# A change to a kernel

A Trainium2 kernel in raw Bass. Each change is traced through the code before it is run; then its result is given, and at the end why.

## The inputs

From the reference program:

~~~python
kernel_name = 'mk_seq_preln_d2_jaxref_r8_545c63'
~~~

The reference program's inputs, by name, type and shape:

~~~text
L0_attn_h_t: float32 [2, 1024, 128]
L0_attn_W_DQ: float32 [128, 32]
L0_attn_b_DQ: float32 [32]
L0_attn_W_UQ: float32 [32, 1024]
L0_attn_b_UQ: float32 [1024]
L0_attn_W_DKV: float32 [128, 32]
L0_attn_b_DKV: float32 [32]
L0_attn_W_UK: float32 [32, 1024]
L0_attn_b_UK: float32 [1024]
L0_attn_W_UV: float32 [32, 1024]
L0_attn_b_UV: float32 [1024]
L0_attn_W_QR: float32 [32, 256]
L0_attn_b_QR: float32 [256]
L0_attn_W_KR: float32 [128, 32]
L0_attn_b_KR: float32 [32]
L0_attn_W_O: float32 [1024, 128]
L0_attn_b_O: float32 [128]
L0_ffn_gate_w: float32 [8, 128]
L0_ffn_expert_gate: float32 [8, 352, 128]
L0_ffn_expert_up: float32 [8, 352, 128]
L0_ffn_expert_down: float32 [8, 128, 352]
L0_ffn_shared_gate: float32 [352, 128]
L0_ffn_shared_up: float32 [352, 128]
L0_ffn_shared_down: float32 [128, 352]
L1_attn_w_qkv: float32 [128, 384]
L1_attn_w_out: float32 [128, 128]
L1_ffn_Wr: float32 [128, 8]
L1_ffn_br: float32 [8]
L1_ffn_W1: float32 [8, 128, 128]
L1_ffn_b1: float32 [8, 128]
L1_ffn_W2: float32 [8, 128, 128]
L1_ffn_b2: float32 [8, 128]
~~~

## The kernel

This version passes the check below. Parts that the changes do not touch are left out, as marked.

~~~python
from contextlib import ExitStack
import numpy as np
import concourse.bass as bass
from concourse import mybir
ALU = mybir.AluOpType
ACT = mybir.ActivationFunctionType
AX_X = mybir.AxisListType.X
F32 = mybir.dt.float32
F32R = mybir.dt.float32r
BF16 = mybir.dt.bfloat16
I32 = mybir.dt.int32
P = 128
# ... lines 13 to 16 left out
TS = S // P
# ... lines 18 to 24 left out
HP = 2
U0 = B * H0 // HP
UH = H0 // HP
QH = S // CH
HQ = HP * QH
NPAIR = TS // 2
SCALE0 = 1.0 / float(DK + DR) ** 0.5
E0, F0 = 8, 352
NE = E0 + 1
FM = [128, 128, 96]
WCOLS = 2 * F0 + 3 * D
# ... lines 36 to 64 left out
CTX1_STOP = [[ST1[u][K1_SPLIT[u] - 1][1][-1][0], ST1[u][K1 - 1][1][-1][0]] for u in range(U1)]
DIAG1 = [[[(o, w) for j, o, w in parts if j >= c * TC] for c, parts in ST1[u]] for u in range(U1)]
DIAG1_UPTO = [[sum(map(len, DIAG1[u][:k + 1])) for k in range(K1)] for u in range(U1)]
NDIAG1 = DIAG1_UPTO[0][-1]
MX0_FIRST = [(h, j, c) for c in range(QH) for j in range(TS) for h in range(HP)]
MX0 = [(h, j, c) for c in range(QH) for h in range(HP) for j in range(TS)]
NMX0 = len(MX0)
def max_slots(u):
    here = [(0, 4), (1, 4), (2, 2), (3, 5), (4, 5)] if u else [(0, 5), (1, 4), (2, 4), (3, 5), (4, 5)]
    slots = [[] for _ in range(TS)]
    n = NMX0 - sum(w for _, w in here)
    for k, w in here:
        for i in range(w):
            slots[k].append((u + 1, n))
            n += 1
    assert n == NMX0
    for k, n, w in ((5, 0, 2), (6, 2, 5), (7, 7, 5)):
        slots[k] = [(u + 2, n + i) for i in range(w)]
    return [[p if p and p[0] < U0 else None for p in row] + [None] * (5 - len(row)) for row in slots]
MAX0_AHEAD = 9
SUMS_MOVE = U0 - 2
OUT_AT = {(U0 - 3, 2): 0, (U0 - 2, 2): 1}
# ... lines 87 to 93 stand in the diff
QUAD0_AT = 5
def maxima1(u):
    tiles = []
    for i0, c in ((0, 0), (TC, 1), (TC, 0)) if u == 0 else ((TC, 1), (TC, 0), (0, 0)):
        if c * TC == i0:
            parts = [((i0, 0, P), (i0 + 2, P, 3 * P)), ((i0 + 1, 0, 2 * P),), ((i0 + 3, 0, CH),)]
        else:
            parts = [((i, 0, CH),) for i in range(i0, i0 + TC)]
        tiles += [(r, c, p) for r in range(HG) for p in parts]
    return tiles
MX1 = [maxima1(u) for u in range(U1)]
MX1_FROM = [{(i0, c): [m[1] == c and m[2][0][0] // TC * TC == i0 for m in MX1[u]].index(True)
             for i0, c in ((TC, 1), (TC, 0), (0, 0))} for u in range(U1)]
MX1_END = [[sum(len(m[2]) for m in MX1[u][:s + 1]) for s in range(len(MX1[u]))] for u in range(U1)]
N_MX1, NMX1 = len(MX1[0]), MX1_END[0][-1]
MX1_SPLIT = [MX1_FROM[u][(0, 0) if half_of(u, 1) == 0 else (TC, 1)] for u in range(U1)]
def first_bank(s):
    if s < MX1_SPLIT[0]:
        return (6, 4, 5)[s % 3]
    return (0, 1, 6)[s % 3] if s < 32 else s % 2
BANK_BEFORE = [max([n for n in range(s) if first_bank(n) == first_bank(s)], default=None) for s in range(N_MX1)]
LAST_IN_CTX_BANK = max(s for s in range(N_MX1) if first_bank(s) == 6)
# ... lines 116 to 135 left out
EARLY_EXPERTS, LATE_EXPERTS = (0, 3, 6, 7), (1, 2, 4, 5)
# ... lines 137 to 150 left out
def build(nc, d, out):
    with ExitStack() as ctx:
# ... lines 153 to 204 left out
        w_hi, w_lo = (rounded[:, 0:E0 * 4 * F0].rearrange("p (e k n) -> p k e n", e=E0, k=2)[:, k] for k in range(2))
        x_hi = rounded[:, 2 * E0 * 2 * F0:2 * E0 * 2 * F0 + CH]
# ... lines 207 to 217 left out
        wm = sb("wm", [P, NE, WCOLS])
# ... lines 219 to 233 left out
        wqkv, wout = wm[:, 0, 0:3 * D], wm[:, 0, 3 * D:4 * D]
        cos, sin = (wm[:, 0, 4 * D + i * TS * DH:4 * D + (i + 1) * TS * DH].rearrange("p (t w) -> p t w", t=TS) for i in range(2))
        later = wm[:, 1, 0:CH]
        v_cur = [wm[:, 2, i * TS * HG * (DH + 1):(i + 1) * TS * HG * (DH + 1)].rearrange("p (t h w) -> p t h w", t=TS, h=HG)
# ... lines 238 to 247 left out
        zero = sb("zero", [P, 1])
        gelu_first = sb("gelu_first", [1, 1])
# ... lines 250 to 255 left out
        rt = wm[0:1, 3, 4 * D:4 * D + 6 * B * E1].rearrange("p (a b e) -> p a b e", a=6, b=B)
        rt64 = wm[0:1, 3, 0:2 * B * E1 * E1].rearrange("p (a b e j) -> p a b e j", a=2, b=B, e=E1)
# ... lines 258 to 260 left out
        experts1 = wm[:, 0:E1, WCOLS - W_EXP1:WCOLS]
        chosen = wm[:, 4:4 + B * TOPK, 0:W_EXP1].rearrange("p (b k) n -> p b k n", b=B)
        half_b2 = wm[:, E0, 0:B * D].rearrange("p (b n) -> p b n", b=B)
# ... lines 264 to 266 left out
        consts = sem("consts")
# ... lines 268 to 274 left out
        cq_copied, ctx_T, rden_ok, pair_add, quad_add, den_mm, bias_add = map(sem, ("rden_ok", "cq_copied", "ctx_T", "pair_add", "quad_add", "den_mm", "bias_add"))
# ... lines 276 to 279 left out
        st_mm, exp_done, pv_mm, ctx_out = map(sem, ("st_mm", "exp_done", "pv_mm", "ctx_out"))
# ... lines 281 to 292 left out
        w_early_ok, w_hi_ok, w_lo_ok = map(sem, ("w_early_ok", "w_hi_ok", "w_lo_ok"))
# ... lines 294 to 307 left out
        N_CONST = 3
# ... lines 309 to 355 left out
        def _(sp):
# ... lines 357 to 369 left out
            sp.dma_start(wm[:], d["wm"]).then_inc(wm_in, 16)
            sp.wait_ge(consts, N_CONST)
# ... lines 372 to 392 left out
            sp.wait_ge(w_lo_ok, E0)
# ... lines 394 to 411 left out
        def _(pool):
# ... lines 413 to 427 left out
            def second_norm_chunk(c):
                for t in range(c * TC, (c + 1) * TC):
                    nc.gpsimd.tensor_scalar(xn[:, t, :], x[:, t, :], mv[:, t, 0:1], lnv[:, 4, t:t + 1],
                                            ALU.subtract, ALU.mult).then_inc(ln_xn, 1)
            pool.wait_ge(cq_lo, 1)
            copy_cq(0, 0, 0)
            pool.wait_ge(cq_lo, 2)
            copy_cq(0, 0, 1)
            pool.wait_ge(ln_step, 10)
            for c in range(2, NCH):
                second_norm_chunk(c)
            nc.gpsimd.memset(zero[:], 0.0).then_inc(consts, 1)
            nc.gpsimd.memset(kstage[0][:].bitcast(F32), 0.0).then_inc(consts, 1)
            nc.gpsimd.memset(qstage[0][:].bitcast(F32), 0.0).then_inc(consts, 1)
            for hf in range(QH):
                copy_cq(1, 0, hf)
            def pair_adds(u, j):
                for i in range(HQ):
                    pool.wait_ge(exp_done, (u * TS + 2 * j + 1) * HQ + i + 1)
                    if i == 0 and u and j < 2:
                        pool.wait_ge(den_mm, DEN_UPTO[u - 1][j + 2])
                    if i == 0 and j == 3:
                        pool.wait_ge(den_mm, DEN_UPTO[u][1])
                    if j == 2:
                        pool.wait_ge(quad_add, u * HQ + i + 1)
# ... lines 453 to 458 stand in the diff
                for c in range(QH):
                    if c == 0:
                        pool.wait_ge(pair_add, ((u + 1) * NPAIR + 2) * HQ)
                    else:
                        pool.wait_ge(ctx_out, QH * u + c)
                    rows = half_rows(u, c)
                    nc.gpsimd.tensor_tensor(ctxT[rows, u // UH, u % UH // 2, c, :], cT[rows, 1, :], cT[rows, 0, :],
                                            ALU.mult).then_inc(ctx_out, 1)
                pool.wait_ge(ctx_out, QH * (u + 1))
            def low_max(u):
                pool.wait_ge(m_split, u * 2 + 1)
                pool.wait_ge(mx_neg_ok, u)
                nc.gpsimd.tensor_tensor(mstage[:, :, :, NZ + 1], mx_neg[:].rearrange("p (h t) -> p h t", h=HP),
                                        mstage[:, :, :, NZ].bitcast(F32), ALU.subtract).then_inc(m_split, 1)
            pool.wait_ge(prep_done, 6)
            pool.wait_ge(ln_xn, NT)
# ... lines 475 to 481 stand in the diff
                        low_max(u + 1)
                    if u == 0:
                        xc = x[:, j * TC:(j + 1) * TC, :]
                        nc.gpsimd.tensor_tensor(xc, xc, vo_bias[:].unsqueeze(1).broadcast_to([P, TC, D]),
                                                ALU.add).then_inc(bias_add, 1)
                    if u in (UH - 1, UH) and j < QH:
                        if j == 0:
                            pool.wait_ge(st_mm, u * TS * HQ)
                        copy_cq((u + 1) % 2, 1, j)
            def scatter(b):
                pool.wait_ge(slot_ok, b + 1)
                for k in range(TOPK):
                    for i in range(TS):
                        nc.gpsimd.indirect_dma_start(
                            xs[b], bass.IndirectOffsetOnAxis(ap=slot_i[:, b, k, i:i + 1], axis=0),
                            xn[:, b * TS + i, :], None).then_inc(scattered[b], 16)
            def gather(c, ts=range(TC)):
                b = c // QH
                if c % QH == 0:
                    for i in range(2):
                        pool.wait_ge(y_store[i], 16 * (b + 1) * NQ // 2)
                if c == 1:
# ... lines 504 to 520 left out
            pool.wait_ge(den_mm, DEN_END[U0 - 1])
# ... lines 522 to 524 left out
            none = zero[:].unsqueeze(2).unsqueeze(3).broadcast_to([P, TS, HG, DH])
# ... lines 526 to 533 left out
            def stage(u, n, dst, src, cols, ts=slice(0, TS), done=None):
# ... lines 535 to 547 left out
                nc.gpsimd.tensor_tensor(lo, raw, hi_a.bitcast(F32), ALU.subtract).then_inc(staged, 1)
# ... lines 549 to 567 left out
            def second_xn(c):
                pool.wait_ge(norm_step, (c + 1) * N_NORM)
                pool.wait_ge(norm_turn, c)
                for t in range(TC):
                    nc.gpsimd.tensor_scalar(xn[:, t, :], x[:, c * TC + t, :], mv[:, c % 2 * TC + t, 0:1],
                                            norm[:, c % 2, 3, t:t + 1], ALU.subtract, ALU.mult).then_inc(norm_xn, 1)
# ... lines 574 to 593 left out
            pool.wait_ge(consts, N_CONST)
# ... lines 595 to 667 left out
        def _(act):
# ... lines 669 to 709 left out
            def context_T(u):
                act.wait_ge(pv_mm, (u + 1) * TS)
                if u:
                    act.wait_ge(ctx_out, QH * u)
# ... lines 714 to 767 left out
            first_cq(1)
            half_ln_act(0, 1)
            first_kv(1)
            z_hi_copy(0, 0, 2)
            z_hi_copy(0, 0, 3)
            copy(identr[:], ident[:]).then_inc(identr_ok, 1)
            first_ckv(0)
            first_xnT(2)
            first_cq(2)
            first_xnT(3)
            first_kv(2)
            first_cq(3)
            first_kv(3)
            first_ckv(1)
            act.wait_ge(rows_fixed, N_ROWS)
            for k in range(2):
                z_hi_copy(1, 1, k)
            act.wait_ge(prep_mm, 3)
            copy(vo[:], ps[:, VO_BANK, :].rearrange("p (c g n) -> p c g n", c=QH, g=2)).then_inc(prep_done, 1)
            act.wait_ge(prep_mm, 4)
            copy(vo_bias[:], ps[:, VO_BIAS_BANK, 0:D]).then_inc(prep_done, 1)
            for k in range(4):
# ... lines 790 to 795 stand in the diff
                    act.wait_ge(wm_in, 16)
                    act.wait_ge(pv_mm, U0 * TS)
                copy(w_hi[:, e, :], wm[:, e, 0:2 * F0]).then_inc(w_hi_ok, 1)
            def shared_silu(c, fs=range(3)):
                for f in fs:
                    n, m = 3 * c + f, FM[f]
                    act.wait_ge(eg_mm, n + 1)
                    if n == 0:
                        act.wait_ge(pair_add, U0 * NPAIR * HQ)
# ... lines 805 to 815 stand in the diff
            def front_turned(c):
                act.wait_ge(norm_turn, c + 1)
                copy(front_xT[c], ps[:, FRONT_BANKS[c], :]).then_inc(norm_xT, 1)
            def front_qkv(c, t):
                i, b, bank = c % 2 * TC + t, c // 2, ps[:, FRONT_BANKS[c], :]
                act.wait_ge(qkv_mm, c * TC + (t + 1))
                copy(v1[:, i, b, :, 0:DH], bank[:, 2 * D:3 * D].rearrange("p (h w) -> p h w", w=DH)).then_inc(v_out, 1)
                copy(big[:, :, i, b, :], bank[:, 0:2 * D].rearrange("p (k n) -> p k n", k=2)).then_inc(qk_out, 1)
            def stack_queries(u, pp, n):
                act.wait_ge(stack_turn, u * 4 + (2 * n + 2))
                copy(queries1(u, half_of(u, n) * TC, TC), ps[:, TURN1_BANK, :]).then_inc(stacked, 1)
            def stack_keys(u, pp, n, r):
                act.wait_ge(stack_turn, u * 4 + (2 * n + 1))
                rows = slice(RS * r, RS * (r + 1))
                copy(key_piece(u, r, half_of(u, n))[rows], ps[rows, TURN1_BANK, :]).then_inc(stacked, 1)
            def block_x_hi(q):
                act.wait_ge(x_turn, q + 1)
                w = QUADS[q % NQ] * P
                copy(xs_hi[q % 2][:, 0:w], ps[:, XT_BANK, 0:w]).then_inc(xs_hi_ok, 1)
            def block_silu(n):
                act.wait_ge(bg_mm, n + 1)
                if n >= 2:
                    act.wait_ge(bh_done, n - 1)
                nc.scalar.activation(pt[:, n % 2, 0:F0], ps[:, n % 2, 0:F0], ACT.Silu).then_inc(bsilu, 1)
# ... lines 840 to 851 left out
            for i in range(N_ALL):
# ... lines 853 to 857 left out
                if c:
                    shared_silu(c, [0])
                block_h_T(i)
                if c == 3:
                    shared_silu(3, [1])
                if i and i != NB:
                    block_y(i - 1)
                if c == 2:
                    block_y(i)
                    shared_silu(2, [1])
                    block_x_hi(NQ)
                    shared_silu(2, [2])
# ... lines 870 to 943 left out
            def unit1(u, pp, s=True, t=True):
                for k in range(K1):
                    for g in range(2):
# ... lines 947 to 953 left out
                        elif k in STACK1_KEYS:
# ... lines 955 to 981 left out
            act.wait_ge(consts, N_CONST)
            copy(key_stack1[0][:, :, CH:S], zero[:].unsqueeze(2).broadcast_to([P, HG, CH])).then_inc(half_zero, 1)
            shared_silu(3, [2])
            nc.scalar.activation(gelu_first[:], zero[0:1, :], ACT.Exp)
# ... lines 986 to 995 left out
            nc.scalar.activation(gelu_first[:], zero[0:1, :], ACT.Gelu)
# ... lines 997 to 1011 left out
        def _(pe):
# ... lines 1013 to 1049 left out
            def make_z(u, k, before):
                h, c = k % HP, k // HP
                b, h0 = u // UH, u % UH * HP
# ... lines 1053 to 1058 left out
            def scores_max(u, n):
                h, j, c = (MX0_FIRST if u == 0 else MX0)[n]
                b, N = u // UH, u * NMX0 + n
                pe.wait_ge(z_lo, 4 * u + (HP * c + h + 1 if u else HP * (c + 1)))
                if c == 0 and (u == 0 and h == 0 or u == UH) and j % TC == 0:
# ... lines 1064 to 1068 left out
            def turn_max(u, k):
# ... lines 1070 to 1075 left out
                elif u:
# ... lines 1077 to 1081 left out
            def scores(u, pp, k, i):
                h, c = i // QH, i % QH
                n = (u * TS + k) * HQ + i
                if k == 0 and i == 0:
                    pe.wait_ge(m_rows, u * 4 + 4)
                    pe.wait_ge(cq_copied, QH * (2 * (u // UH) + min(u % UH, 1) + 1))
                if n >= 2:
                    pe.wait_ge(exp_done, n - 1)
                mm(ps[:, ST0_BANKS[i % 2], :], key_stack[pp][0:NZM, h, k * P:(k + 1) * P],
                   query_stack[pp][0:NZM, h, c * CH:(c + 1) * CH], start=True, stop=True).then_inc(st_mm, 1)
            def values(u, pp, k):
                if k == 0 and u:
                    pe.wait_ge(ctx_T, u)
                pe.wait_ge(exp_done, (u * TS + k + 1) * HQ)
                for i in range(HQ):
                    ins = mm(ps[ctx_rows(pp, i), CTX_BANK, :], ckv[:, k, u // UH, :], pt0(k, i), start=(k == 0), stop=(k == TS - 1))
                ins.then_inc(pv_mm, 1)
            def denominators(u, pp, j):
                first = 0 if u == U0 - 1 else 1
                if j == first and u:
                    pe.wait_ge(rden_ok, 4 * u)
                if j == 1 and u < U0 - 1:
                    pe.wait_ge(quad_add, (u + 1) * HQ)
                else:
                    pe.wait_ge(pair_add, (u * NPAIR + j + 1) * HQ)
                for i in range(HQ):
                    ins = mm(ps[ctx_rows(pp, i), DEN_BANK, :], ones[:, 0:DC], sums(u, j - first if j == first else j)[i],
                             start=(j == first), stop=(j == NPAIR - 1))
# ... lines 1110 to 1116 stand in the diff
                    pe.wait_ge(o_add, 1)
                for t in range(TC):
                    o = ps[:, OUT_BANKS[c], t * P:(t + 1) * P]
                    for g in range(2):
                        ins = mm(o, ctxT[:, b, g, cc, t * P:(t + 1) * P], vo[:, cc, g, :], start=(g == 0), stop=(g == 1))
                ins.then_inc(o_mm, 1)
            def second_turns(c):
                pe.wait_ge(ln_xn, NT + (c + 1) * TC)
                if c == 0:
                    pe.wait_ge(max_done, U0 * NMX0)
                if c == 2:
                    pe.wait_ge(ctx_T, U0)
                    pe.wait_ge(h_done, 2)
                if c == 3:
                    pe.wait_ge(slot_ok, 1)
                for t in range(TC):
                    ins = nc.tensor.transpose(ps[:, XNT1_BANKS[c], t * P:(t + 1) * P], xn[:, c * TC + t, :], ident[:])
                ins.then_inc(ln_turn, 1)
            def gate_logits(b, c):
                pe.wait_ge(ln_xT, NCH + 2 * b + (2 if b else c + 1))
                for t in range(c * TC, (c + 1) * TC):
                    ins = mm(ps[:, ROUTE_BANKS[b], 2 * P * b + t * E0:2 * P * b + (t + 1) * E0],
                             xnT[:, (b * TS + t) * P:(b * TS + t + 1) * P], gw[:], start=True, stop=True)
                ins.then_inc(gate_mm, 1)
            def expert_counts(b):
                pe.wait_ge(chosen_in, b + 1)
                o, m = 2 * P * b + TS * E0, chosen0[:, b, :]
                mm(ps[:, ROUTE_BANKS[b], o:o + TS * E0], prefix[:, 0, :], m, start=True, stop=False)
                for t in range(1, TS):
                    mm(ps[:, ROUTE_BANKS[b], o + t * E0:o + TS * E0], prefix[:, 1, :], m[:, 0:(TS - t) * E0], start=False,
                       stop=(t == TS - 1))
                o += TS * E0
                for t in range(TS):
                    ins = mm(ps[:, ROUTE_BANKS[b], o:o + E0], prefix[:, 1, :], m[:, t * E0:(t + 1) * E0], start=(t == 0),
                             stop=(t == TS - 1))
                ins.then_inc(count_mm, 1)
            def unit0(u, pp):
                slots = max_slots(u)
                def piece(k, n):
                    if slots[k][n]:
                        scores_max(*slots[k][n])
                def turn(k, end):
                    if u + 1 < U0 and (k, end) in TURN0_AT:
                        turn_max(u + 1, TURN0_AT[k, end])
                for k in range(TS):
# ... lines 1162 to 1175 stand in the diff
                    for i in range(2, HQ):
                        scores(u, pp, k, i)
                        piece(k, i)
                    piece(k, 4)
                    if k in Z0_AT:
                        du, n = Z0_AT[k]
                        if u + du < U0:
                            make_z(u + du, n, None if n == 2 else 4 * (u + du) + n)
                    turn(k, 1)
                    if (u, k) in OUT_AT:
                        o_mms(OUT_AT[u, k])
                    if u == U0 - 1 and k == 1:
                        second_turns(0)
                        second_turns(1)
                    if u == U0 - 1 and k in (2, 3):
# ... lines 1191 to 1198 stand in the diff
                ins = mm(ps[0:65, PREP_BANKS[g], r * NZ:(r + 1) * NZ], uk[:, h, :], uq[:, h, :], start=True, stop=True)
                if r == 3:
                    ins.then_inc(prep_mm, 1)
            pe.wait_ge(proj_in, 16 * PROJ_LOADS)
            first_turns(0)
            pe.wait_ge(fixed, N_FIXED)
            first_cq(0)
            first_kv(0)
            first_turns(1)
            pe.wait_ge(prep_done, 4)
            pe.wait_ge(rows_fixed, N_ROWS_FIRST)
            first_z(0)
            first_z(1)
            first_cq(1)
            for n in range(NMX0):
                scores_max(0, n)
                if n == 2:
                    first_kv(1)
                if n == 4:
                    first_z(2)
                if n == 6:
                    first_z(3)
# ... lines 1221 to 1248 left out
            pe.wait_ge(consts, N_CONST)
# ... lines 1250 to 1268 left out
            def shared_up(c, fs=range(3)):
                for f in fs:
                    n, m = 3 * c + f, FM[f]
                    if n >= 2:
                        pe.wait_ge(h_done, n - 1)
                    if n == 1:
                        pe.wait_ge(ctx_T, U0)
                    if n == 3:
                        pe.wait_ge(rden_ok, 4 * U0)
                    for bank, w0, done in ((gate_bank(n), 0, eg_mm), (up_bank(n), F0, eu_mm)):
                        mm(ps[0:m, bank, :], wm[:, E0, w0 + f * P:w0 + f * P + m], xnT[:, c * CH:(c + 1) * CH],
                           start=True, stop=True).then_inc(done, 1)
            def shared_down(c, ts=range(TC)):
                pe.wait_ge(h_done, 3 * c + 3)
                if c < 2:
                    pe.wait_ge(o_add, 3 + c)
                elif c == 2:
                    pe.wait_ge(slot_ok, B)
                else:
                    pe.wait_ge(h_done, 3 * c + 2)
                for t in ts:
                    for f in range(3):
                        m = FM[f]
                        ins = mm(ps[:, DOWN_BANKS[c], t * P:(t + 1) * P], hidden_pt(3 * c + f)[0:m, t * P:(t + 1) * P],
                                 wm[0:m, E0, 2 * F0 + f * D:2 * F0 + (f + 1) * D], start=(f == 0), stop=(f == 2))
# ... lines 1294 to 1304 stand in the diff
            second_turns(3)
            shared_down(1)
            gate_logits(1, 0)
            gate_logits(1, 1)
            def front_turn(c):
                pe.wait_ge(norm_xn, c * TC + TC)
                if c == 0:
                    pe.wait_ge(moe_add, B + 1)
                if c == 1:
                    pe.wait_ge(qk_out, c * TC)
                for t in range(TC):
                    ins = nc.tensor.transpose(ps[:, FRONT_BANKS[c], t * P:(t + 1) * P], xn[:, t, :], ident[:])
                ins.then_inc(norm_turn, 1)
            def front_qkv(c, t):
                if t == 0:
                    pe.wait_ge(norm_xT, c + 1)
                else:
                    pe.wait_ge(qk_out, c * TC + t)
                mm(ps[:, FRONT_BANKS[c], 0:3 * D], front_xT[c][:, t * P:(t + 1) * P], wqkv,
                   start=True, stop=True).then_inc(qkv_mm, 1)
            def block_x_turns(q):
                pe.wait_ge(x_load[q % 2], 16 * (q // 2 + 1))
# ... lines 1327 to 1331 left out
            def turn_stack(u, pp, n, before):
# ... lines 1333 to 1335 left out
                elif n < 2:
# ... lines 1337 to 1343 left out
            def block_up(n):
# ... lines 1345 to 1350 left out
                for bank, w0, done in ((n % 2, 0, bg_mm), (2 + n % 2, F0, bu_mm)):
                    o = ps[:, bank, 0:F0]
                    whi, wlo = (w[:, bass.ds(e, 1), w0:w0 + F0].rearrange("p o n -> p (o n)") for w in (w_hi, w_lo))
# ... lines 1354 to 1364 left out
            def block_down(n):
                pe.wait_ge(bh_T, n + 1)
                for f in range(3):
                    m = FM[f]
                    wd = wm[0:m, bass.ds(expert_of[n], 1), 2 * F0 + f * D:2 * F0 + (f + 1) * D].rearrange("p o n -> p (o n)")
# ... lines 1370 to 1372 left out
            def scores_max1(u, pp, s):
# ... lines 1374 to 1390 left out
                elif s >= 2:
                    pe.wait_ge(max1_done, u * NMX1 + MX1_END[u][s - 2])
                elif u:
# ... lines 1394 to 1401 left out
            pe.wait_ge(w_lo_ok, E0)
            pe.wait_ge(block_ok, 1)
            block_up(0)
            for i in range(N_ALL):
# ... lines 1406 to 1412 left out
                if c:
                    shared_up(c, [0])
                block_h_turns(i)
                if c == 3:
                    shared_up(3, [1])
                if i and i != NB:
                    block_down(i - 1)
                if c == 2:
                    block_down(i)
                    shared_up(2, [1])
                    block_x_turns(NQ)
                    shared_up(2, [2])
# ... lines 1425 to 1427 left out
                if i == COUNTS_AT:
                    expert_counts(1)
# ... lines 1430 to 1501 left out
            def maxima_piece(u, pp, s, k, r):
                for n in range(first_slot(u, HG * k + r), first_slot(u, HG * k + r + 1)):
                    if n < N_MX1:
                        scores_max1(u, pp, n)
                    elif s:
# ... lines 1507 to 1588 left out
            def unit1(u, pp, s=True, t=True):
                for k in range(K1):
                    for r in range(HG):
# ... lines 1592 to 1597 left out
                        elif k == 0 and s:
# ... lines 1599 to 1626 left out
            shared_up(3, [2])
# ... lines 1628 to 1667 left out
        def _(dve):
            v = nc.vector
            def norm_chunk(c):
                for t in range(c * TC, (c + 1) * TC):
                    v.tensor_scalar(xn[:, t, :], x[:, t, :], mv[:, t, 0:1], lnv[:, 4, t:t + 1],
                                    ALU.subtract, ALU.mult).then_inc(ln_xn, 1)
# ... lines 1674 to 1722 left out
            def first_cq_lo(c):
                cols, bank = slice(c * CH, (c + 1) * CH), CQ_BANKS[c]
                dve.wait_ge(cq_hi, c + 1)
                v.scalar_tensor_tensor(out=cq[DC:2 * DC, cols], in0=ps[DC:2 * DC, bank, :], scalar=bdq[DC:2 * DC, 0:1],
                                       in1=cq[DC:2 * DC, cols].bitcast(F32), op0=ALU.add,
                                       op1=ALU.subtract).then_inc(cq_lo, 1)
            def z_lo_part(u, pp, k):
# ... lines 1730 to 1733 left out
                v.tensor_tensor(key_stack[pp][rows, h, cols], ps[rows, z_bank(u, k), :],
                                key_stack[pp][rows, h, cols].bitcast(F32), ALU.subtract).then_inc(z_lo, 1)
# ... lines 1736 to 1740 left out
            def split_max(u):
# ... lines 1742 to 1745 left out
                if u:
                    return
                dve.wait_ge(mx_ok, u + 1)
                m = mx[pp][:, 0:n].rearrange("p (h t) -> p h t", h=HP)
                v.tensor_scalar(mstage[:, :, :, NZ], m, -1.0, None, ALU.mult).then_inc(m_split, 1)
                dve.wait_ge(m_split, u * 2 + 1)
                v.scalar_tensor_tensor(out=mstage[:, :, :, NZ + 1], in0=m, scalar=-1.0,
                                       in1=mstage[:, :, :, NZ].bitcast(F32), op0=ALU.mult,
                                       op1=ALU.subtract).then_inc(m_split, 1)
            def context_rden(u, q):
                if q == 0:
                    dve.wait_ge(den_mm, DEN_END[u])
                    if u:
                        dve.wait_ge(ctx_out, QH * u)
                cols = slice(q * P, (q + 1) * P)
                v.reciprocal(cT[:, 0, cols], ps[:, DEN_BANK, cols]).then_inc(rden_ok, 1)
            def quad_sum(u, i):
                dve.wait_ge(pair_add, (u * NPAIR + 1) * HQ + i + 1)
                v.tensor_tensor(sums(u, 0)[i], sums(u, 0)[i], sums(u, 1)[i], ALU.add).then_inc(quad_add, 1)
            def last_sums(j):
                u = U0 - 1
                for i in range(HQ):
                    dve.wait_ge(exp_done, (u * TS + 2 * j + 1) * HQ + i + 1)
                    if i == 0:
                        dve.wait_ge(pair_add, (u * NPAIR + j) * HQ)
                        dve.wait_ge(den_mm, DEN_UPTO[u][j - 2])
                    v.tensor_tensor(sums(u, j)[i], pt0(0, i), pt0(1, i), ALU.add).then_inc(pair_add, 1)
            def last_context(u):
                for q in range(4):
                    context_rden(u, q)
                dve.wait_ge(rden_ok, 4 * (u + 1))
                dve.wait_ge(ctx_T, u + 1)
                for c in range(QH):
                    rows = half_rows(u, c)
                    v.tensor_tensor(ctxT[rows, u // UH, u % UH // 2, c, :], cT[rows, 1, :], cT[rows, 0, :],
                                    ALU.mult).then_inc(ctx_out, 1)
            def add_output1(c):
                dve.wait_ge(o_mm, c + 1)
                if c == 0:
                    dve.wait_ge(bias_add, NCH)
                xc = x[:, c * TC:(c + 1) * TC, :].rearrange("p t n -> p (t n)")
                v.tensor_tensor(xc, ps[:, OUT_BANKS[c], :], xc, ALU.add).then_inc(o_add, 1)
                dve.wait_ge(o_add, c + 1)
            def second_stats(t0, t1):
                for t in range(t0, t1):
                    v.bn_stats(stats[:, t, :], x[:, t, :]).then_inc(ln_stats, 1)
                for t in range(t0, t1):
                    dve.wait_ge(ln_stats, NT + t + 1)
                    v.bn_aggr(mv[:, t, :], stats[:, t, :]).then_inc(ln_aggr, 1)
            def unit0(u):
                slots = max_slots(u)
                def pieces(k, *ns):
                    for n in ns:
                        if slots[k][n]:
                            maximum(*slots[k][n])
                def z_lo_at(k):
                    du, n = Z0_AT[k]
# ... lines 1803 to 1810 stand in the diff
                pieces(0, 2, 3, 4)
                pieces(1, 0, 1, 2, 3, 4)
                rden(0)
                z_lo_at(1)
                rden(1)
                pieces(2, 0)
                rden(2)
                pieces(2, 1, 2, 3, 4)
                rden(3)
                if (u, 2) in OUT_AT:
                    add_output1(OUT_AT[u, 2])
                pieces(3, 0, 1, 2, 3, 4)
                z_lo_at(3)
                pieces(4, 0, 1, 2, 3, 4)
                if u + 1 < U0:
                    split_max(u + 1)
                z_lo_at(4)
                for k in range(5, TS):
                    pieces(k, 0, 1)
                    if u < U0 - 1 and k == QUAD0_AT:
                        quad_sum(u, 0)
                        quad_sum(u, 1)
# ... lines 1833 to 1838 left out
                if u == U0 - 2:
# ... lines 1840 to 1842 left out
                    dve.wait_ge(den_mm, DEN_END[SUMS_MOVE - 1])
# ... lines 1844 to 1861 left out
                if n == 1:
                    first_cq_lo(1)
                if n == 3:
                    half_rstd(0, 1)
                if n == 8:
                    z_lo_part(0, 0, 2)
                if n == 10:
                    z_lo_part(0, 0, 3)
                if n == 15:
                    first_cq_lo(2)
                if n == 19:
                    first_cq_lo(3)
                if n == 27:
                    z_lo_part(1, 1, 0)
                if n == 30:
                    z_lo_part(1, 1, 1)
            split_max(0)
            for n in range(MAX0_AHEAD):
                maximum(1, n)
            def early_weights():
                dve.wait_ge(wm_in, 16)
                dve.wait_ge(st_mm, (U0 - 1) * TS * HQ)
                dve.wait_ge(m_turn, 4 * U0)
# ... lines 1885 to 1893 stand in the diff
                if u == U0 - 1:
                    early_weights()
                unit0(u)
            gs = Steps(gate_step)
            def over(a, n):
                return a.unsqueeze(2).broadcast_to([P, TS, n])
            def probabilities(b):
                ts = slice(b * TS, (b + 1) * TS)
                logits = ps[:, ROUTE_BANKS[b], 2 * P * b:2 * P * b + TS * E0].rearrange("p (t e) -> p t e", e=E0)
                dve.wait_ge(gate_mm, QH * (b + 1))
                n = gs.mark(v.tensor_reduce(g1[:, 0, ts], logits, AX_X, ALU.max))
                dve.wait_ge(gate_step, n)
                v.tensor_tensor(g8[:, 0, ts], logits, over(g1[:, 0, ts], E0), ALU.subtract).then_inc(gate_sub, 1)
            def probabilities_normed(b):
                ts = slice(b * TS, (b + 1) * TS)
                dve.wait_ge(gate_exp, b + 1)
                n = gs.mark(v.tensor_reduce(g1[:, 1, ts], g8[:, 1, ts], AX_X, ALU.add))
                dve.wait_ge(gate_step, n)
                n = gs.mark(v.reciprocal(g1[:, 2, ts], g1[:, 1, ts]))
                dve.wait_ge(gate_step, n)
                n = gs.mark(v.tensor_tensor(g8[:, 2, ts], g8[:, 1, ts], over(g1[:, 2, ts], E0), ALU.mult))
                dve.wait_ge(gate_step, n)
# ... lines 1916 to 1995 left out
                n = gs.mark(v.tensor_reduce(g1[:, 1, ts], share[:, ts, :], AX_X, ALU.add))
                dve.wait_ge(gate_step, n)
                n = gs.mark(v.tensor_scalar(g1[:, 2, ts], g1[:, 1, ts], 1e-20, None, ALU.add))
                dve.wait_ge(gate_step, n)
                n = gs.mark(v.reciprocal(g1[:, 3, ts], g1[:, 2, ts]))
                dve.wait_ge(gate_step, n)
                gs.mark(v.tensor_tensor(share[:, ts, :], share[:, ts, :], over(g1[:, 3, ts], TOPK), ALU.mult))
            def shared_hidden(c, f):
                n, m = 3 * c + f, FM[f]
                dve.wait_ge(silu_done, n + 1)
                dve.wait_ge(eu_mm, n + 1)
                v.tensor_tensor(hidden_pt(n)[0:m], ps[0:m, up_bank(n), :], silu_pt(n)[0:m], ALU.mult).then_inc(h_done, 1)
            def shared_add(c):
                dve.wait_ge(ed_mm, c + 1)
                xc = x[:, c * TC:(c + 1) * TC, :].rearrange("p t n -> p (t n)")
                v.tensor_tensor(xc, ps[:, DOWN_BANKS[c], :], xc, ALU.add).then_inc(moe_add, 1)
            dve.wait_ge(w0_in, 16 * W0_LOADS)
            probabilities(0)
            probabilities_normed(0)
            ranks(0, 0)
            last_sums(2)
            ranks(0, 1)
# ... lines 2018 to 2025 stand in the diff
                low_weights(e)
            for c in range(2, NCH):
                add_output1(c)
                second_stats(c * TC, (c + 1) * TC)
                shared_hidden(0 if c == 2 else 1, 2 if c == 2 else 0)
            half_var(1, 1)
            quick_estimate(1)
            shared_hidden(1, 1)
            quick_newton(1)
            shared_hidden(1, 2)
            quick_newton(1)
            quick_newton(1)
            dve.wait_ge(half_step, hs.n)
            norm_chunk(2)
            norm_chunk(3)
            shared_add(0)
            shared_add(1)
            probabilities(1)
            def mix(c, k, t):
                if k == 0 and t == 0:
                    dve.wait_ge(gathered_in[c], 16 * TC * TOPK)
                    dve.wait_ge(moe_add, NCH if c >= 2 else B)
# ... lines 2048 to 2054 left out
            def norm_op(c, n):
# ... lines 2056 to 2064 left out
                elif n == TC:
                    v.tensor_copy(tmp, stats[:, t0:t0 + TC, 0]).then_inc(norm_step, 1)
                elif n < m:
                    t = t0 + n - TC - 1
                    v.bn_aggr(mv[:, t, :], stats[:, t, :]).then_inc(norm_step, 1)
                elif n == m:
                    v.tensor_scalar(var, mv[:, t0:t0 + TC, 1], EPS, None, ALU.add).then_inc(norm_step, 1)
                elif n == m + 1:
                    v.tensor_scalar(neg, var, -0.5, None, ALU.mult).then_inc(norm_step, 1)
                elif n == m + 2:
                    v.tensor_scalar(bits, var.bitcast(I32), 1, None, ALU.logical_shift_right).then_inc(norm_step, 1)
                elif n == m + 3:
                    v.tensor_scalar(r.bitcast(I32), bits, -1.0, float(0x5F3759DF), ALU.mult, ALU.add).then_inc(norm_step, 1)
                elif (n - m - 4) % 3 == 0:
                    v.tensor_tensor(tmp, r, r, ALU.mult).then_inc(norm_step, 1)
                elif (n - m - 4) % 3 == 1:
# ... lines 2081 to 2093 left out
            def second_front(c, n):
                if n < TOPK * TC:
                    mix(c, n // TC, n % TC)
                elif n < TOPK * TC + N_NORM:
                    norm_op(c, n - TOPK * TC)
            def front_xn(c):
# ... lines 2100 to 2104 left out
                for t in range(TC):
                    v.tensor_scalar(xn[:, t, :], x[:, c * TC + t, :], mv[:, c * TC + t, 0:1], norm[:, c, 3, t:t + 1],
                                    ALU.subtract, ALU.mult).then_inc(norm_xn, 1)
# ... lines 2108 to 2119 left out
            def block_x_lo(q):
                dve.wait_ge(xs_hi_ok, q + 1)
                w = QUADS[q % NQ] * P
                v.tensor_tensor(xs_lo[q % 2][:, 0:w], ps[:, XT_BANK, 0:w], xs_hi[q % 2][:, 0:w].bitcast(F32),
                                ALU.subtract).then_inc(xs_lo_ok, 1)
            def block_hidden(n):
                dve.wait_ge(bsilu, n + 1)
                dve.wait_ge(bu_mm, n + 1)
                v.tensor_tensor(pt[:, 2 + n % 2, 0:F0], ps[:, 2 + n % 2, 0:F0], pt[:, n % 2, 0:F0],
# ... lines 2129 to 2188 left out
            def split_max1(u, pp, n):
# ... lines 2190 to 2200 left out
                v.scalar_tensor_tensor(out=lo, in0=m, scalar=-1.0, in1=hi.bitcast(F32), op0=ALU.mult,
                                       op1=ALU.subtract).then_inc(m1_split, 1)
# ... lines 2203 to 2219 left out
            def unit1(u, pp, s):
                for k in range(K1):
                    for r in range(HG):
                        for n in range(first_slot(u, HG * k + r), first_slot(u, HG * k + r + 1)):
# ... lines 2224 to 2227 left out
                            elif s:
# ... lines 2229 to 2254 left out
            def last_norm(c):
# ... lines 2256 to 2272 left out
                for t in range(c * TC, (c + 1) * TC):
                    v.tensor_scalar(xn[:, t, :], x[:, t, :], mv[:, t, 0:1], lnv[:, 4, t:t + 1],
                                    ALU.subtract, ALU.mult).then_inc(last_xn, 1)
# ... lines 2276 to 2326 left out
def lay_out(i):
# ... lines 2328 to 2339 left out
    dnp[:, :F0] = dn
    dnp = dnp.reshape(NE, 3, P, D).transpose(2, 0, 1, 3).reshape(P, NE, 3 * D)
    wm = np.concatenate([up.transpose(2, 0, 1), uu.transpose(2, 0, 1), dnp], 2)
# ... lines 2343 to 2350 left out
    out = {
# ... lines 2352 to 2367 left out
        "gw": a["L0_ffn_gate_w"].T, "tri": tri, "wm": wm,
# ... lines 2369 to 2385 left out
~~~

## The check

Each version is built for the chip and then run in the instruction-level simulator with its race detector on. The run must end, and the outputs must be finite and agree with the reference within bounds. A version can fail by a data race, a semaphore race, a deadlock, NaN or inf, wrong values, a read of memory that it has not written, or a refusal by the build. The simulator fills memory that was never written with NaN and refuses most reads of bytes that still belong to an earlier tile.

## Change 1, to the kernel above

~~~diff
--- before.py
+++ after.py
@@ -87,7 +87,7 @@
 Z0_FIRST = 2
 Z0_AT = {1: (1, 3), 3: (2, 0), 4: (2, 1)}
 TURN0_AT = {(5, 1): 0, (6, 0): 1, (6, 1): 2, (7, 0): 3}
-DEN0_AT = [{3: 0, 5: 1, 7: 2} if u == U0 - 1 else {6: 1, 7: 2} for u in range(U0)]
+DEN0_AT = [{3: 0, 5: 1, 7: 2} if u == U0 - 1 else {7: 1} for u in range(U0)]
 N_DEN = [NPAIR if u == U0 - 1 else NPAIR - 1 for u in range(U0)]
 DEN_END = [sum(N_DEN[:u + 1]) for u in range(U0)]
 DEN_UPTO = [[DEN_END[u] - NPAIR + j + 1 for j in range(NPAIR)] for u in range(U0)]
@@ -453,6 +453,11 @@
                     if i == 0 and u == SUMS_MOVE and j == 0:
                         pool.wait_ge(z_mm, 4 * U0)
                     nc.gpsimd.tensor_tensor(sums(u, j)[i], pt0(0, i), pt0(1, i), ALU.add).then_inc(pair_add, 1)
+            def early_low_weights():
+                for n, e in enumerate(EARLY_EXPERTS):
+                    pool.wait_ge(w_early_ok, n + 1)
+                    nc.gpsimd.tensor_tensor(w_lo[:, e, :], wm[:, e, 0:2 * F0], w_hi[:, e, :].bitcast(F32),
+                                            ALU.subtract).then_inc(w_lo_ok, 1)
             def contexts_out(u):
                 pool.wait_ge(rden_ok, 4 * (u + 1))
                 pool.wait_ge(ctx_T, u + 1)
@@ -475,7 +480,10 @@
             pool.wait_ge(ln_turn, NCH)
             for u in range(U0):
                 for j in range(NPAIR if u + 1 < U0 else 2):
-                    pair_adds(u, j)
+                    if u + 1 < U0:
+                        pair_adds(u, j)
+                    elif j == 0:
+                        early_low_weights()
                     if u and j == 1:
                         contexts_out(u - 1)
                     if j == 1 and u + 1 < U0:
@@ -790,6 +798,8 @@
                 max_rows(0, k)
             for u in range(U0):
                 unit0(u, u % 2)
+            act.wait_ge(consts, N_CONST)
+            nc.scalar.activation(gelu_first[:], zero[0:1, :], ACT.Silu)
             context_T(U0 - 1)
             def hi_weights(e):
                 if e == LATE_EXPERTS[0]:
@@ -805,11 +815,10 @@
                     if n >= 2:
                         act.wait_ge(h_done, n - 1)
                     nc.scalar.activation(silu_pt(n)[0:m], ps[0:m, gate_bank(n), :], ACT.Silu).then_inc(silu_done, 1)
-            for e in LATE_EXPERTS[0:3]:
+            shared_silu(0, range(2))
+            for e in LATE_EXPERTS:
                 hi_weights(e)
-            shared_silu(0)
-            for e in LATE_EXPERTS[3:]:
-                hi_weights(e)
+            shared_silu(0, range(2, 3))
             shared_silu(1)
             second_xnT(2)
             second_xnT(3)
@@ -1110,7 +1119,7 @@
                 ins.then_inc(den_mm, 1)
             def o_mms(c):
                 b, cc = c // QH, c % QH
-                pe.wait_ge(ctx_out, QH * UH * (b + 1))
+                pe.wait_ge(ctx_out, QH * UH * (b + 1) - (1 if c == QH else 0))
                 if c < 2:
                     pe.wait_ge(z_lo, 4 * (U0 - 1 + c))
                 if c == 1:
@@ -1162,14 +1171,16 @@
                     for i in range(2):
                         scores(u, pp, k, i)
                         piece(k, i)
+                        if u == U0 - 1 and k == TS - 1 and i == 1:
+                            expert_counts(0)
                         if k == i == 0 and u + 1 < U0:
                             make_z(u + 1, Z0_FIRST, None)
                     if k:
                         values(u, pp, k - 1)
                     elif u:
                         values(u - 1, 1 - pp, TS - 1)
-                    if k == 1 and u:
-                        denominators(u - 1, 1 - pp, NPAIR - 1)
+                    if k < 2 and u:
+                        denominators(u - 1, 1 - pp, NPAIR - 2 + k)
                     if k in DEN0_AT[u]:
                         denominators(u, pp, DEN0_AT[u][k])
                     turn(k, 0)
@@ -1191,8 +1202,6 @@
                         if k == 2:
                             pe.wait_ge(w0_in, 16 * W0_LOADS)
                         gate_logits(0, k - 2)
-                    if u == U0 - 1 and k == 6:
-                        expert_counts(0)
             pe.wait_ge(zmap_in, 16 * ZMAP_LOADS)
             for h in range(H0):
                 g, r = h // 4, h % 4
@@ -1294,11 +1303,11 @@
                 if TC - 1 in ts:
                     ins.then_inc(ed_mm, 1)
             pe.wait_ge(wm_in, 16)
+            denominators(U0 - 1, 1, NPAIR - 1)
             shared_up(0, range(2))
-            denominators(U0 - 1, 1, NPAIR - 1)
-            shared_up(0, range(2, 3))
             for c in range(2, NCH):
                 o_mms(c)
+            shared_up(0, range(2, 3))
             shared_up(1)
             shared_down(0)
             second_turns(2)
@@ -1803,8 +1812,12 @@
                     if u + du < U0:
                         z_lo_part(u + du, (u + du) % 2, n)
                 def rden(q):
+                    if u == U0 - 1 and q == 0:
+                        last_sums(0)
                     if u:
                         context_rden(u - 1, q)
+                    if u == U0 - 1 and q == 3:
+                        last_sums(1)
                 pieces(0, 0, 1)
                 if u + 1 < U0:
                     z_lo_part(u + 1, 1 - u % 2, Z0_FIRST)
@@ -1885,9 +1898,6 @@
                 dve.wait_ge(cq_copied, 4 * QH)
                 for n, e in enumerate(EARLY_EXPERTS):
                     v.tensor_copy(w_hi[:, e, :], wm[:, e, 0:2 * F0]).then_inc(w_early_ok, 1)
-                for n, e in enumerate(EARLY_EXPERTS):
-                    dve.wait_ge(w_early_ok, n + 1)
-                    low_weights(e)
             def low_weights(e):
                 v.tensor_tensor(w_lo[:, e, :], wm[:, e, 0:2 * F0], w_hi[:, e, :].bitcast(F32), ALU.subtract).then_inc(w_lo_ok, 1)
             for u in range(U0):
@@ -2018,8 +2028,8 @@
             slots(0)
             last_sums(3)
             block_experts(0)
+            last_context(U0 - 1)
             shared_hidden(0, 0)
-            last_context(U0 - 1)
             shared_hidden(0, 1)
             for n, e in enumerate(LATE_EXPERTS):
                 dve.wait_ge(w_hi_ok, n + 1)
~~~

### Trace

1. The hunks, in order:
 - `DEN0_AT`: units before the last use `{7: 1}` in place of `{6: 1, 7: 2}` (DEN_BANK, `den_mm`).
 - Pool gains `early_low_weights` (`w_lo`, `w_early_ok`, `w_lo_ok`).
 - In the Pool unit loop, the last unit no longer runs `pair_adds`. At j == 0 it runs `early_low_weights`.
 - ACT: a Silu on `gelu_first` is added after the units.
 - ACT: the order of `shared_silu(0, …)` and `hi_weights` changes.
 - PE `o_mms`: the `ctx_out` wait drops by one when c == QH.
 - PE `unit0`: `expert_counts(0)` moves from after k = 6 to inside k = 7. `denominators(u-1, …, NPAIR-2+k)` runs at k = 0 and 1.
 - PE after the units: the last `denominators` now precedes `shared_up(0, range(2))`, and the third up-projection follows `o_mms`.
 - DVE `rden`: the last unit runs `last_sums(0)` before q = 0 and `last_sums(1)` after q = 3.
 - DVE `early_weights` loses its low-part loop.
 - DVE: `last_context` moves ahead of `shared_hidden(0, 0)`.

2. Constants. `max_slots` fills `slots[7]` of `range(TS)`, and `{7: 2}` is a k of the last unit with NPAIR-1 = 3 issued later. So TS = 8 and NPAIR = 4. `HP = 2`. The four-way uses (`4 * u` in `z_lo`, `for i in range(2, HQ)` after `range(2)`) agree with QH = 2 and HQ = 4. Write u = U0-1 = L. `N_DEN[L]` = 4 and the others are 3.

3. Denominator order for units before the last. At k = 7, `denominators(u, pp, 1)` starts the group (first = 1). In the next unit j = 2 runs at k = 0 and j = 3 at k = 1. That is three increments, matching `N_DEN` = 3. Could Pool deadlock at pair 3? It waits `den_mm >= DEN_UPTO[u][1]` = DEN_END[u]-2, the first group of the unit, issued at k = 7. That group waits `quad_add >= (u+1)*HQ`, met by quad sums that need only pair 1. PE issues it after scores k = 7, i = 0, 1, and those need only earlier exps. No cycle is printed.

4. Reuse of `sums` across units. Pool's pair 0 of unit u+1 waits `DEN_UPTO[u][2]` = DEN_END[u]-1, met at k = 0. Pair 1 waits `DEN_UPTO[u][3]` = DEN_END[u], met at k = 1. PE's scores up to k = 1, i = 1 precede the second. Whether ACT's exp into `pt0` waits on Pool is in left-out lines, but pair 0 needs exps of k = 1, which come after both k = 0 steps in PE order. This part closes on the printed waits.

5. Pair sums of the last unit: who increments `pair_add`? Pool now takes `if u + 1 < U0: pair_adds(u, j)`, so its last contribution ends at L*NPAIR*HQ = 16L. The next increments must come from DVE `last_sums(0)`, called in `rden(0)` of unit L.

6. What does `last_sums(0)` wait for? Its body is printed whole and the diff does not alter it. For i = 0, j = 0:
 - `exp_done >= (8L + 1)*4 + 1`: the first exp of k = 1. PE issues these scores with nothing of `last_sums` in front, so this can be met.
 - `pair_add >= (L*4 + 0)*4` = 16L: met by Pool after unit L-1.
 - `den_mm >= DEN_UPTO[u][j - 2]`, with j - 2 = -2.

 Python takes index -2 of a four-entry list as index 2. `DEN_UPTO[L][2]` = DEN_END[L] - 4 + 2 + 1 = DEN_END[L] - 1. The former calls `last_sums(2)` and `last_sums(3)` gave indices 0 and 1, so the negative index is new.

7. Who can bring `den_mm` to DEN_END[L]-1? DEN_END[L-1] = DEN_END[L]-4 after unit L-1's three groups (j = 2 and 3 at k = 0 and 1 of unit L). Three more groups are needed: `denominators(L, …)` for j = 0, 1, 2, placed at k = 3, 5, 7 by `{3: 0, 5: 1, 7: 2}`.

8. Can the first of those run? With first = 0 in unit L, at k = 3 it waits `rden_ok >= 4*L` and then `pair_add >= (L*4 + 0 + 1)*4` = 16L+4.
 - `pair_add` stands at 16L, and its only next increment is the `v.tensor_tensor(sums(u, j)[i], …)` of `last_sums(0)`, behind the wait of step 6.
 - `rden_ok` also falls short. `context_rden(L-1, q)` stands behind `last_sums(0)` on the DVE queue, so `rden_ok` stays at 4(L-1).

 DVE waits for three PE groups, and PE's first of them waits for DVE. This is a cycle in two ways.

9. Could another engine release it? Pool in unit L runs `early_low_weights`, then at j = 1 `contexts_out(L-1)`, which waits `rden_ok >= 4*L`, and so it stalls too. ACT increments neither `pair_add` nor `den_mm` in any printed line. The names are `pair_add` in Pool and DVE, and `den_mm` only in PE `denominators`. PE issues in program order, so the later group cannot pass k = 3. Even past this, `last_sums(1)` would wait index -1, DEN_END[L], a group PE issues after the unit.

10. Remaining places, briefly.
 - `early_low_weights`: Pool reads `w_hi[:, e]` after `w_early_ok >= n+1`, and DVE's copies in `early_weights` come behind `wm_in`, `st_mm`, `m_turn` and `cq_copied`. The removed DVE loop's data order is carried by that wait. All operands are SBUF, legal for GpSimd. `w_lo_ok` still totals 4 + 4.
 - `zero` is read by ACT after `consts >= 3`.
 - `expert_counts(0)` at k = 7, and the `o_mms` wait lowered by one at c = QH, are reached only after k = 3 of unit L, so they cannot be met first.

11. Does a race come earlier? Before unit L only the `DEN0_AT` move acts. Its DEN_BANK group still starts after `rden_ok >= 4u` and its reads of `sums` follow `quad_add` or `pair_add`. In unit L, Pool's early low parts run before the stall, ordered by `w_early_ok`. Their overlap with aliased regions of `rounded` rests on left-out lines, but the DVE waits ahead of the copies are those that preceded the old low parts.

12. Weighing. The negative index makes DVE wait for `den_mm` = DEN_END[L]-1 before the first pair sum of the last unit, while PE's first denominator group there needs that pair sum. It holds on every schedule and no other engine can break it. The forecast is a deadlock in the last attention unit of layer 0, with DVE, PE and Pool stalled. A race on hidden aliasing is a remote alternative.

Verdict before the run: it deadlocks (chance of passing: 2 in 100).

### Result

The version deadlocked.

~~~text
DeadlockException: Deadlock detected!
simulate(): machine quiescent with 14 timeline(s) still parked — deadlock:
  Core 0: DVE waits for PE, PE waits for ACT, ACT waits for DVE.
  Core 0: DVE is stuck at I-12151 (TensorTensor, kernel.py:1781): den_mm (Sem140) is 21 and must be >= 24. PE I-5395 (Matmult, kernel.py:1117) would add 1, but comes 17 instructions after I-5372, where PE is stuck; 3 more instructions would add to it.
  Core 0: PE is stuck at I-5372 (Matmult, kernel.py:1099): exp_done (Sem158) is 232 and must be >= 233. ACT I-2007 (Activation, kernel.py:717) would add 1, but ACT is stuck at it; 23 more instructions would add to it.
  Core 0: ACT is stuck at I-2007 (Activation, kernel.py:717): pair_add (Sem138) is 1
~~~

## Trying a fix

Step 6 of the trace found this: I-12151 is `last_sums(0)` behind index -2, so DVE wants `den_mm` 24 at 21. PE and ACT stall one step earlier than step 8 puts it, at k = 2. `last_sums(1)` has the same slip, index -1.

~~~diff
--- before.py
+++ after.py
@@ -1778,5 +1778,5 @@
                     if i == 0:
                         dve.wait_ge(pair_add, (u * NPAIR + j) * HQ)
-                        dve.wait_ge(den_mm, DEN_UPTO[u][j - 2])
+                        dve.wait_ge(den_mm, DEN_UPTO[u][0] + j - 2)
                     v.tensor_tensor(sums(u, j)[i], pt0(0, i), pt0(1, i), ALU.add).then_inc(pair_add, 1)
             def last_context(u):
~~~

The waits become 20, 21, 22 and 23 for j = 0 to 3. The first two equal Pool's former `DEN_UPTO[u - 1][j + 2]`, and both groups are issued by k = 1; the last two are unchanged. Pair 0 then frees ACT, and pair 1 needs only group 0 at k = 3. The risk is what the deadlock hid: bank reuse by the moved `shared_up` and `o_mms`, whose bank numbers are left out. A pass is more likely than not. Chance of passing: 80 in 100.

The patched version passed the check.

The pass confirms that the corrected targets close the cycle and that index -1 went with it; the patched version was not run on a chip. It cures the fault and gives up no hunk, though the change was tested only as a whole. "pair 1 needs only group 0 at k = 3" is wrong as a reading of its waits: `last_sums(1)` waits for `den_mm` 21, the previous unit's last group, for the four sums of pair 0 and for the four exps of k = 3. It depends on group 0 only through the last two of those exps, whose scores PE issues behind that group. The bank worry guessed at left-out lines. The printed code shows no other place to mend.

## Why change 1 failed

The rule is Python's indexing joined to in-order queues: a negative subscript counts from the end of the list, so the wait named a group of the same unit that PE issues behind work needing this very sum. It comes from the code.

Before the change DVE called `last_sums` only with 2 and 3, so no index was negative. Pairs 0 and 1 went through Pool's `pair_adds`, whose guard for j < 2 looks at the previous unit. A chip would hang too, since these are real semaphore waits (not run).

The trace in hindsight. Steps 5 to 7 decided it. Step 8's cycle stands in the code, but its k = 3 group is not reached.

Step 12's "with DVE, PE and Pool stalled" leaves out ACT, which the message names in the loop. Step 11's "Before unit L only the `DEN0_AT` move acts" is false: `denominators(u - 1, 1 - pp, NPAIR - 2 + k)` at k < 2 also acts from unit 1 on.

Steps 4 and 11 leaned partly on left-out lines. Step 9 already saw the index -1 of `last_sums(1)`; in the patched version that call waits for the previous unit's last group.

To carry over. When a helper written for late loop indices is called with earlier ones, recompute every subscript such as `DEN_UPTO[u][j - 2]` for the new arguments. A negative index silently picks a later semaphore target, which may belong to work behind the wait.
